# A change to a kernel

A Trainium2 kernel in Tile for eight cores. Each change is traced through the code before it is run; then its result is given, and at the end why.

## The inputs

From the reference program:

~~~python
kernel_name = 'mk_seq_preln_d1_jaxref_r8_30cbd6'
_drawn_inputs = setup_float32
def setup_float32(seed: int=0):
    np.random.seed(seed)
    _w = jnp.asarray
    def _L0_attn_setup():
        import jax, jax.numpy as jnp
        import numpy as np
        DIM = 128
        B, N = (8, 512)
        EPS = 1e-06
        key = jax.random.key(0)
        k1, k2, k3, k4 = jax.random.split(key, 4)
        x = jax.random.normal(k1, (B, N, DIM), dtype=jnp.float32)
        s = 1.0 / np.sqrt(DIM)
        W_qkv = jax.random.uniform(k2, (3 * DIM, DIM), jnp.float32, -s, s)
        W_out = jax.random.uniform(k3, (DIM, DIM), jnp.float32, -s, s)
        b_out = jax.random.uniform(k4, (DIM,), jnp.float32, -s, s)
        return {'x': x, 'W_qkv': W_qkv, 'W_out': W_out, 'b_out': b_out}
    _L0_attn_in = _L0_attn_setup()
    def _L0_ffn_setup():
        import math
        import jax, jax.numpy as jnp
        from jax import lax
        import numpy as np
        E = 16
        K = 2
        CF = 1.25
        key = jax.random.key(0)
        k0, k1, k2, k3, k4 = jax.random.split(key, 5)
        B, S, D, H = (2, 256, 128, 128)
        scale = 0.02
        return {'x': jax.random.normal(k0, (B, S, D), dtype=jnp.float32), 'router_w': jax.random.normal(k1, (D, E), dtype=jnp.float32) * scale, 'gate_w': jax.random.normal(k2, (E, D, H), dtype=jnp.float32) * scale, 'up_w': jax.random.normal(k3, (E, D, H), dtype=jnp.float32) * scale, 'down_w': jax.random.normal(k4, (E, H, D), dtype=jnp.float32) * scale}
    _L0_ffn_in = _L0_ffn_setup()
    _d = {'L0_attn_x': _L0_attn_in['x'], 'L0_attn_W_qkv': _L0_attn_in['W_qkv'], 'L0_attn_W_out': _L0_attn_in['W_out'], 'L0_attn_b_out': _L0_attn_in['b_out'], 'L0_ffn_router_w': _L0_ffn_in['router_w'], 'L0_ffn_gate_w': _L0_ffn_in['gate_w'], 'L0_ffn_up_w': _L0_ffn_in['up_w'], 'L0_ffn_down_w': _L0_ffn_in['down_w']}
    _x0 = _d['L0_attn_x']
    _d['L0_attn_x'] = jax.random.normal(jax.random.fold_in(jax.random.key(0), 1), (16, 256, 128), dtype=_x0.dtype)
    del _x0
    return _d
def setup_float32(seed=0):
    import zlib
    import numpy as np
    out = dict(_drawn_inputs(seed))
    spreads = {}
    factors = {'L0_ffn_router_w': 8.0, 'L0_ffn_gate_w': 8.0, 'L0_ffn_up_w': 8.0, 'L0_ffn_down_w': 8.0}
    for name, (base, spread) in spreads.items():
        noise = np.random.default_rng([zlib.crc32(name.encode()), seed]).standard_normal(out[name].shape)
        drawn = base * np.exp(spread * noise) if base else spread * noise
        out[name] = jnp.asarray(drawn.astype(out[name].dtype))
    for name, factor in factors.items():
        out[name] = (out[name] * factor).astype(out[name].dtype)
    return out
def setup_inputs():
    return {k: jnp.asarray(v).astype(jnp.bfloat16) for k, v in setup_float32(0).items()}
~~~

## The kernel

This version passes the check below.

~~~python
import itertools
import struct
import concourse.bass as bass
import concourse.tile as tile
from concourse import mybir
from concourse.libnrt import CoreAddress, get_dma_mask_from_physical
from concourse.replica_groups import logical_to_physical_core_id
F32 = mybir.dt.float32
BF16 = mybir.dt.bfloat16
AF = mybir.ActivationFunctionType
OP = mybir.AluOpType
AX = mybir.AxisListType
ET = mybir.EngineType
D = 128
E = 16
CAP = 640.0
OUT = 3
EPS_HI = struct.unpack("<f", struct.pack("<I", struct.unpack("<I", struct.pack("<f", 1e-6))[0] & 0xFFFF0000))[0]
ALL = ("core_a", "core_b", "hbm")
def input_shard_spec():
    return {"L0_attn_x": (ALL, None, None)}
def kernel(tc: tile.TileContext, ins: dict, outs: list) -> None:
    nc = tc.nc
    x_d = ins["L0_attn_x"]
    wqkv_d = ins["L0_attn_W_qkv"]
    wout_d = ins["L0_attn_W_out"]
    bout_d = ins["L0_attn_b_out"]
    rw_d = ins["L0_ffn_router_w"]
    gw_d = ins["L0_ffn_gate_w"]
    uw_d = ins["L0_ffn_up_w"]
    dw_d = ins["L0_ffn_down_w"]
    out = outs[0]
    V, S, G, T = nc.vector, nc.scalar, nc.gpsimd, nc.tensor
    with (
        tc.sbuf_pool(name="const", bufs=1) as cp,
        tc.sbuf_pool(name="work", bufs=1) as wp,
        tc.sbuf_pool(name="moe", bufs=3) as mp,
        tc.psum_pool(name="psR", bufs=1) as pr_,
        tc.psum_pool(name="psA", bufs=1, reuse_waits="tile") as pa,
        tc.manual_schedule(engines={ET.PE, ET.Activation, ET.DVE, ET.Pool, ET.SP}),
    ):
        x_sb = wp.tile([128, 2, 2, D], BF16, name="x_sb")
        nc.sync.dma_start(
            out=x_sb[:].rearrange("p b j d -> p b (j d)"),
            in_=x_d[:, :, :].rearrange("b (p j) d -> p b (j d)", j=2),
        )
        wout = cp.tile([128, D], BF16, name="wout")
        S.dma_start(out=wout[:], in_=wout_d[:, :])
        wqkv = cp.tile([128, 3, D], BF16, name="wqkv")
        nc.sync.dma_start(out=wqkv[:], in_=wqkv_d[:, :].rearrange("(c e) d -> e c d", c=3))
        bout = cp.tile([128, D], BF16, name="bout")
        nc.sync.dma_start(out=bout[:], in_=bout_d[:].partition_broadcast(128))
        rw = cp.tile([128, E], BF16, name="rw")
        nc.sync.dma_start(out=rw[:], in_=rw_d[:, :])
        gw = cp.tile([128, E, D], BF16, name="gw")
        uw = cp.tile([128, E, D], BF16, name="uw")
        dw = cp.tile([128, E, D], BF16, name="dw")
        for h in range(2):
            s = slice(8 * h, 8 * h + 8)
            nc.sync.dma_start(out=gw[:, s, :], in_=gw_d[s, :, :].rearrange("e d h -> d e h"))
            nc.sync.dma_start(out=uw[:, s, :], in_=uw_d[s, :, :].rearrange("e d h -> d e h"))
        nc.sync.dma_start(out=dw[:], in_=dw_d[:, :, :].rearrange("e d h -> d e h"))
        S.preload_act_table(AF.Sqrt)
        idb = cp.tile([128, 128], BF16, name="idb")
        eps1 = cp.tile([128, 1], F32, name="eps1")
        ones = cp.tile([128, 128], BF16, name="ones")
        mean_w = cp.tile([128, 128], BF16, name="mean_w")
        tri = cp.tile([128, 2, 128], BF16, name="tri")
        sel = cp.tile([8, 8], BF16, name="sel")
        vo = wp.tile([128, 4, 130], BF16, name="vo")
        V.memset(eps1[:], 1e-5)
        onef = cp.tile([1, 128], F32, name="onef")
        V.memset(onef[:], 1.0)
        eps6 = cp.tile([1, 2], BF16, name="eps6")
        V.memset(eps6[:, 0:1], EPS_HI)
        V.memset(eps6[:, 1:2], 1e-6 - EPS_HI)
        V.memset(ones[:], 1.0)
        V.memset(tri[:], 1.0)
        V.memset(mean_w[:], 1.0 / D)
        V.memset(sel[:], 1.0)
        V.memset(vo[:, :, 128:129], 1.0)
        G.affine_select(
            out=idb[:], in_=ones[:], pattern=[[1, 128]], base=0, channel_multiplier=-1,
            compare_op=OP.is_equal, fill=0.0,
        )
        x4 = x_sb[:].rearrange("p b j d -> p (b j) d")
        def bank(tag, shape, dt, name):
            return pa.tile(shape, dt, name=name, tag=tag)
        warm = pa.tile([128, 128], F32, name="warm", tag="W")
        def spin(n):
            for _ in range(n):
                T.matmul(warm[:], lhsT=ones[:], rhs=ones[:], start=True, stop=True)
        spin(24)
        def ln_sqrt(mv, rs, b):
            S.activation(out=rs[:, 2 * b:2 * b + 2, :], in_=mv[:, :, 1:2], func=AF.Sqrt, bias=eps1[:])
        def ln_apply(mv, rs, src, dst, b):
            V.reciprocal(out=rs[:, 2 * b:2 * b + 2, :], in_=rs[:, 2 * b:2 * b + 2, :])
            for j in range(2):
                t = 2 * b + j
                V.tensor_scalar(
                    out=dst[:, t, :], in0=src[:, t, :], scalar1=mv[:, j, 0:1], scalar2=rs[:, t, :],
                    op0=OP.subtract, op1=OP.mult,
                )
        B2 = range(2)
        rs1 = wp.tile([128, 4, 1], F32, name="rs1")
        xn = wp.tile([128, 4, D], BF16, name="xn")
        xnT = wp.tile([128, 4, 128], BF16, name="xnT")
        k_sb = wp.tile([128, 4, 128], BF16, name="k_sb")
        qT = wp.tile([128, 512], BF16, name="qT")
        kvw = wp.tile([128, 2, 130], BF16, name="kvw")
        wT_ps = pr_.tile([128, 3, 128], BF16, name="wT_ps", tag="rA")
        wT = cp.tile([128, 4, 128], BF16, name="wT")
        wvo_ps = pa.tile([128, 128], F32, name="wvo_ps", tag="V0")
        def bn(src, st, b):
            for j in range(2):
                V.bn_stats(out=st[:, j, :], in_=src[:, 2 * b + j, :])
        def aggr(st, mv):
            for j in range(2):
                V.bn_aggr(out=mv[:, j, :], in_=st[:, j, :])
        st1 = [wp.tile([128, 2, 6], F32, name=f"st1{b}") for b in B2]
        mv1 = [wp.tile([128, 2, 2], F32, name=f"mv1{b}") for b in B2]
        bn(x4, st1[0], 0)
        aggr(st1[0], mv1[0])
        bn(x4, st1[1], 1)
        T.transpose(wT_ps[:, 2, :], wout[:], idb[:])
        T.transpose(wT_ps[:, 0, :], wqkv[:, 0, :], idb[:])
        T.transpose(wT_ps[:, 1, :], wqkv[:, 1, :], idb[:])
        spin(4)
        ln_sqrt(mv1[0], rs1, 0)
        S.copy(out=wT[:, 3, :], in_=wT_ps[:, 2, :])
        S.copy(out=wT[:, 0:2, :], in_=wT_ps[:, 0:2, :])
        ln_apply(mv1[0], rs1, x4, xn, 0)
        aggr(st1[1], mv1[1])
        T.matmul(wvo_ps[:], lhsT=wqkv[:, 2, :], rhs=wT[:, 3, :], start=True, stop=True)
        ln_sqrt(mv1[1], rs1, 1)
        idf = cp.tile([128, 128], F32, name="idf")
        G.tensor_copy(out=idf[:], in_=idb[:])
        rwf = cp.tile([128, E], F32, name="rwf")
        G.tensor_copy(out=rwf[:], in_=rw[:])
        xb = wp.tile([128, 4, D], F32, name="xb")
        for b in B2:
            G.tensor_tensor(
                out=xb[:, 2 * b:2 * b + 2, :], in0=x4[:, 2 * b:2 * b + 2, :],
                in1=bout[:].unsqueeze(1).broadcast_to([128, 2, D]), op=OP.add,
            )
        for i in range(2):
            G.affine_select(
                out=tri[:, i, :], in_=tri[:, i, :], pattern=[[1, 128]], base=0, channel_multiplier=-1,
                compare_op=OP.is_gt if i == 0 else OP.is_ge, fill=0.0,
            )
        strict, incl = tri[:, 0, :], tri[:, 1, :]
        pid = nc.sync.partition_id()
        G.affine_select(
            out=sel[:], in_=sel[:], pattern=[[1, 8]], base=0, channel_multiplier=-1, compare_op=OP.is_gt, fill=0.0
        )
        selc = cp.tile([8, 1], BF16, name="selc")
        nc.sync.dma_start(out=selc[:], in_=sel[:, bass.ds(pid, 1)])
        pert = cp.tile([1, 4, E], F32, name="pert")
        G.iota(pert[:], pattern=[[0, 4], [1, E]], base=0, channel_multiplier=0, allow_small_or_imprecise_dtypes=True)
        G.tensor_scalar(out=pert[:], in0=pert[:], scalar1=-2.0e-6, scalar2=0.0, op0=OP.mult, op1=OP.add)
        every = [wp.tile([128, 8, 2, D], BF16, name=f"every{b}") for b in B2]
        cm_ps = pr_.tile([128, E], F32, name="cm_ps", tag="rA")
        rwc = cp.tile([128, E], F32, name="rwc")
        v_ps, num_ps, xnT_ps = [], [], []
        def xn_transpose(b):
            xnT_ps.append(bank(f"X{b}", [128, 2, 128], BF16, f"xnT_ps{b}"))
            for j in range(2):
                T.transpose(xnT_ps[b][:, j, :], xn[:, 2 * b + j, :], idb[:])
        k_ps, q_ps = [], []
        def keys(b):
            k_ps.append(bank(f"V{b}", [128, 2, 128], F32, f"k_ps{b}"))
            for j in range(2):
                T.matmul(k_ps[b][:, j, :], lhsT=xnT[:, 2 * b + j, :], rhs=wT[:, 1, :], start=True, stop=True)
        def relu_k(b):
            V.tensor_scalar(
                out=k_sb[:, 2 * b:2 * b + 2, :], in0=k_ps[b][:], scalar1=0.0, scalar2=1e-6, op0=OP.max, op1=OP.add
            )
        def values(b):
            v_ps.append(bank(f"X{b}", [128, 2, 128], F32, f"v_ps{b}"))
            for j in range(2):
                T.matmul(v_ps[b][:, j, :], lhsT=xnT[:, 2 * b + j, :], rhs=wT[:, 2, :], start=True, stop=True)
        def queries(b):
            q_ps.append(bank(f"Q{b}", [128, 256], F32, f"q_ps{b}"))
            T.matmul(
                q_ps[b][:], lhsT=wT[:, 0, :], rhs=xnT[:, 2 * b:2 * b + 2, :].rearrange("p t c -> p (t c)"),
                start=True, stop=True,
            )
        def v_evac(b):
            S.copy(out=vo[:, 2 * b:2 * b + 2, 0:128], in_=v_ps[b][:])
        def key_value(b):
            kvw_ps = bank(f"V{b}", [128, 129], F32, f"kvw_ps{b}")
            for j in range(2):
                T.matmul(kvw_ps[:], lhsT=k_sb[:, 2 * b + j, :], rhs=vo[:, 2 * b + j, 0:129], start=(j == 0), stop=(j == 1))
            S.copy(out=kvw[:, b, 0:129], in_=kvw_ps[:])
        def den_eps(b):
            n = bank(f"Q{b}", [128, 2, 256], F32, f"num_ps{b}")
            num_ps.append(n)
            for j in range(2):
                for i in range(2):
                    T.matmul(
                        n[:, j, 128:129], lhsT=ones[0:1, :], rhs=eps6[:, i:i + 1],
                        start=(i == 0 and j == 0), stop=False, skip_group_check=True,
                    )
        def numerator(b):
            for j in range(2):
                t = 2 * b + j
                T.matmul(
                    num_ps[b][:, j, 0:129], lhsT=qT[:, 128 * t:128 * t + 128], rhs=kvw[:, b, 0:129],
                    start=False, stop=True, skip_group_check=True,
                )
        xn_transpose(0)
        S.copy(out=wT[:, 2, :], in_=wvo_ps[:])
        V.tensor_copy(out=xnT[:, 0:2, :], in_=xnT_ps[0][:])
        ln_apply(mv1[1], rs1, x4, xn, 1)
        spin(3)
        T.matmul(cm_ps[:], lhsT=mean_w[:], rhs=rw[:], start=True, stop=True)
        keys(0)
        relu_k(0)
        values(0)
        queries(0)
        V.tensor_scalar(out=qT[:, 0:256], in0=q_ps[0][:], scalar1=0.0, scalar2=1e-6, op0=OP.max, op1=OP.add)
        V.tensor_tensor(out=rwc[:], in0=rwf[:], in1=cm_ps[:], op=OP.subtract)
        xn_transpose(1)
        v_evac(0)
        S.copy(out=xnT[:, 2:4, :], in_=xnT_ps[1][:])
        spin(2)
        key_value(0)
        den_eps(0)
        queries(1)
        keys(1)
        numerator(0)
        values(1)
        S.activation(out=qT[:, 256:512], in_=q_ps[1][:], func=AF.Relu)
        G.tensor_scalar(out=qT[:, 256:512], in0=qT[:, 256:512], scalar1=1e-6, scalar2=None, op0=OP.add)
        x1 = wp.tile([128, 4, D], F32, name="x1")
        z = wp.tile([128, 4, 1], F32, name="z")
        rs2 = wp.tile([128, 4, 1], F32, name="rs2")
        xn2 = wp.tile([128, 4, D], BF16, name="xn2")
        xTf = wp.tile([128, 4, 128], F32, name="xTf")
        xTb = wp.tile([128, 512], BF16, name="xTb")
        lgc = pr_.tile([128, 8, E], F32, name="lgc", tag="rA")
        lg, cnt_ps = lgc[:, 0:4, :], lgc[0:1, 4:8, :].rearrange("p (b k) e -> p b (k e)", b=2)
        def recip_den(b):
            s = slice(2 * b, 2 * b + 2)
            V.reciprocal(out=z[:, s, :], in_=num_ps[b][:, :, 128:129])
        def x1_transpose(b):
            ps = bank(f"X{b}", [128, 2, 128], F32, f"x1T{b}")
            for j in range(2):
                T.transpose(ps[:, j, :], x1[:, 2 * b + j, :], idf[:])
            return ps
        def logits(b):
            for t in (2 * b, 2 * b + 1):
                T.matmul(
                    lgc[:, t, :], lhsT=xTf[:, t, :], rhs=rwc[:], start=False, stop=True, skip_group_check=True
                )
        def xn2_transpose(b):
            xT = bank(f"Q{b}", [128, 2, 128], BF16, f"xT{b}")
            for j in range(2):
                T.transpose(xT[:, j, :], xn2[:, 2 * b + j, :], idb[:])
            return xT
        def residual1(t):
            V.scalar_tensor_tensor(
                out=x1[:, t, :], in0=num_ps[t // 2][:, t % 2, 0:128], scalar=z[:, t, :], in1=xb[:, t, :],
                op0=OP.mult, op1=OP.add,
            )
        T.matmul(
            lg, lhsT=onef[:], rhs=pert[:].rearrange("p t e -> p (t e)"), start=True, stop=False, skip_group_check=True
        )
        recip_den(0)
        relu_k(1)
        v_evac(1)
        key_value(1)
        den_eps(1)
        spin(4)
        numerator(1)
        residual1(0)
        residual1(1)
        st2 = [wp.tile([128, 2, 6], F32, name=f"st2{b}") for b in B2]
        mv2 = [wp.tile([128, 2, 2], F32, name=f"mv2{b}") for b in B2]
        bn(x1, st2[0], 0)
        aggr(st2[0], mv2[0])
        recip_den(1)
        ps0 = x1_transpose(0)
        ln_sqrt(mv2[0], rs2, 0)
        residual1(2)
        V.reciprocal(out=rs2[:, 0:2, :], in_=rs2[:, 0:2, :])
        residual1(3)
        bn(x1, st2[1], 1)
        aggr(st2[1], mv2[1])
        S.copy(out=xTf[:, 0:2, :], in_=ps0[:])
        spin(10)
        for t, tag in ((2, "X1"), (3, "V1")):
            ps1 = bank(tag, [128, 128], F32, f"x1T{t}")
            T.transpose(ps1[:], x1[:, t, :], idf[:])
            S.copy(out=xTf[:, t, :], in_=ps1[:])
        G.tensor_scalar(
            out=xn2[:, 0, :], in0=x1[:, 0, :], scalar1=mv2[0][:, 0, 0:1], scalar2=rs2[:, 0, :],
            op0=OP.subtract, op1=OP.mult,
        )
        GP, UP, SG, US = {}, {}, {}, {}
        gbanks, ubanks = itertools.cycle(("V0", "W", "Q0")), itertools.cycle(("X0", "V1", "X1", "Q1"))
        def project(ps, w, e, b):
            c = slice(0, 512) if b is None else slice(256 * b, 256 * b + 256)
            T.matmul(ps[:, c], lhsT=w[:, e, :], rhs=xTb[:, c], start=True, stop=True, skip_group_check=True)
        def gate(e, b=None):
            if e not in GP:
                GP[e] = bank(next(gbanks), [128, 512], F32, f"g_ps{e}")
            project(GP[e], gw, e, b)
        def up(e, b=None):
            if e not in UP:
                UP[e] = bank(next(ubanks), [128, 512], F32, f"u_ps{e}")
            project(UP[e], uw, e, b)
        logits(0)
        ln_sqrt(mv2[1], rs2, 1)
        V.tensor_scalar(
            out=xn2[:, 1, :], in0=x1[:, 1, :], scalar1=mv2[0][:, 1, 0:1], scalar2=rs2[:, 1, :],
            op0=OP.subtract, op1=OP.mult,
        )
        xT0 = xn2_transpose(0)
        logits(1)
        S.copy(out=xTb[:, 0:256], in_=xT0[:].rearrange("p t c -> p (t c)"))
        S.preload_act_table_set("silu_and_others")
        gate(0, 0)
        up(0, 0)
        ln_apply(mv2[1], rs2, x1, xn2, 1)
        xT1 = xn2_transpose(1)
        gate(1, 0), up(1, 0)
        gate(2, 0), up(2, 0)
        m8 = wp.tile([128, 4, 8], F32, name="m8")
        for t in range(4):
            V.max(out=m8[:, t, :], in_=lgc[:, t, :])
        V.tensor_copy(out=xTb[:, 256:512], in_=xT1[:].rearrange("p t c -> p (t c)"))
        h_all = wp.tile([128, E, 512], BF16, name="h_all")
        hw = wp.tile([128, 4, E, 128], BF16, name="hw")
        WB = wp.tile([128, 4, E, 128], BF16, name="WB")
        def silu(e):
            SG[e] = mp.tile([128, 512], BF16, name="sg", bufs=6)
            S.activation(out=SG[e][:], in_=GP[e][:], func=AF.Silu)
        def evac(e):
            US[e] = mp.tile([128, 512], BF16, name="us", bufs=4)
            S.copy(out=US[e][:], in_=UP[e][:])
        def mul(eng, e):
            u = US[e] if e in US else UP[e]
            eng.tensor_tensor(out=h_all[:, e, :], in0=u[:], in1=SG[e][:], op=OP.mult)
        def weigh(eng, t, a, b):
            eng.tensor_tensor(
                out=hw[:, t, a:b, :], in0=h_all[:, a:b, 128 * t:128 * t + 128], in1=WB[:, t, a:b, :], op=OP.mult
            )
        oh = wp.tile([128, 4, 2, E], BF16, name="oh")
        oht = oh[:].rearrange("p t k e -> p t (k e)")
        dl = wp.tile([128, 4, E + 1], F32, name="dl")
        th = wp.tile([128, 4, E + 1], F32, name="th")
        om = wp.tile([128, 4, E + 1], F32, name="om")
        r = wp.tile([128, 4, E + 1], F32, name="r")
        w2 = wp.tile([128, 4, 1], F32, name="w2")
        zn = wp.tile([128, 4, 1], F32, name="zn")
        zs = wp.tile([128, 4, 1], F32, name="zs")
        xz = wp.tile([128, 2, D], BF16, name="xz")
        ohe = wp.tile([128, 4, 2, E], F32, name="ohe")
        wk = wp.tile([128, 4, 2, E], F32, name="wk")
        wmf = wp.tile([128, OUT], F32, name="wmf")
        sc = wp.tile([128, OUT, D], BF16, name="sc")
        wm = wp.tile([128, 8, 4, 2], BF16, name="wm")
        wr = wp.tile([8, 8, 128], BF16, name="wr")
        cntf = wp.tile([1, 2, 32], BF16, name="cntf")
        allc = wp.tile([8, 2, 32], BF16, name="allc")
        V.tensor_tensor(
            out=oh[:], in0=lg.unsqueeze(2).broadcast_to([128, 4, 2, E]),
            in1=m8[:, :, 0:2].unsqueeze(3).broadcast_to([128, 4, 2, E]), op=OP.is_equal,
        )
        V.tensor_tensor(out=dl[:, :, E:E + 1], in0=m8[:, :, 1:2], in1=m8[:, :, 0:1], op=OP.subtract)
        V.tensor_tensor(
            out=dl[:, :, 0:E], in0=lg, in1=m8[:, :, 0:1].broadcast_to([128, 4, E]), op=OP.subtract
        )
        V.tensor_tensor(out=dl[:], in0=dl[:], in1=rs2[:].broadcast_to([128, 4, E + 1]), op=OP.mult)
        gate(0, 1)
        silu(0)
        for b in B2:
            for j in range(2):
                T.matmul(
                    cnt_ps[:, b, :], lhsT=ones[:, 0:1], rhs=oht[:, 2 * b + j, :], start=False, stop=(j == 1),
                    skip_group_check=True,
                )
        V.tensor_copy(out=cntf[:], in_=cnt_ps)
        up(0, 1)
        S.activation(out=th[:], in_=dl[:], func=AF.Tanh, scale=0.5)
        gate(1, 1)
        silu(1)
        up(1, 1), gate(2, 1)
        silu(2)
        with tc.collective(replica_groups=[list(range(8))], shared_outs=[allc[:]], sems=1) as cc:
            (recv,) = cc.sems
            inc = cc.remote_dma_broadcast_einops(
                allc[:].rearrange("p b f -> p (b f)"), cntf[:].rearrange("p b f -> p (b f)"), remote_sem=recv,
                repeat="R p f -> S (R p) f",
            )
            cc.wait_inc(recv, inc, acquire=[allc[:]])
        G.tensor_scalar(out=om[:], in0=th[:], scalar1=-1.0, scalar2=1.0, op0=OP.mult, op1=OP.add)
        G.tensor_scalar(out=w2[:], in0=th[:, :, E:E + 1], scalar1=1.0, scalar2=None, op0=OP.add)
        G.tensor_tensor(out=ohe[:, :, 1, :], in0=oh[:, :, 1, :], in1=w2[:].broadcast_to([128, 4, E]), op=OP.mult)
        G.tensor_copy(out=ohe[:, :, 0, :], in_=oh[:, :, 0, :])
        mul(V, 0)
        V.reciprocal(out=r[:, :, E:E + 1], in_=om[:, :, E:E + 1])
        G.tensor_tensor(
            out=ohe[:, :, 1, :], in0=ohe[:, :, 1, :], in1=r[:, :, E:E + 1].broadcast_to([128, 4, E]), op=OP.mult
        )
        gate(3)
        silu(3)
        cum_ps = pr_.tile([128, 2, 2, 32], F32, name="cum_ps", tag="rA")
        ohv = oh[:].rearrange("p (b j) k e -> p b j (k e)", b=2)
        def acc(o, l, rhs, first=False, last=False):
            T.matmul(o, lhsT=l, rhs=rhs, start=first, stop=last, skip_group_check=True)
        acc(cum_ps[:], strict, ohv[:, :, 1:2, :].broadcast_to([128, 2, 2, 32]), first=True)
        acc(cum_ps[:, :, 0, :], strict, ohv[:, :, 0, :])
        acc(cum_ps[:, :, 1, :], incl, ohv[:, :, 0, :])
        for j in range(2):
            acc(cum_ps[:, 1, :, :], ones[:], ohv[:, 0, j:j + 1, :].broadcast_to([128, 2, 32]))
        for b in B2:
            acc(
                cum_ps[:].rearrange("p b j f -> p (b j) f"), selc[:].broadcast_to([8, 128]),
                allc[:, b:b + 1, :].broadcast_to([8, 4, 32]), last=(b == 1),
            )
        mul(V, 1)
        V.scalar_tensor_tensor(
            out=wk[:].rearrange("p t k e -> p t (k e)"), in0=cum_ps[:].rearrange("p b j f -> p (b j) f"), scalar=CAP,
            in1=ohe[:].rearrange("p t k e -> p t (k e)"), op0=OP.is_lt, op1=OP.mult,
        )
        V.tensor_tensor(
            out=wm[:].rearrange("p l t g -> p t g l"),
            in0=wk[:, :, 0, :].rearrange("p t (g l) -> p t g l", g=2),
            in1=wk[:, :, 1, :].rearrange("p t (g l) -> p t g l", g=2), op=OP.add,
        )
        G.tensor_tensor(out=wmf[:], in0=wk[:, 3, 0, 0:OUT], in1=wk[:, 3, 1, 0:OUT], op=OP.add)
        gate(4)
        silu(4)
        up(2, 1)
        mul(V, 2)
        up(3), gate(5)
        evac(3)
        mul(G, 3)
        silu(5)
        V.reciprocal(out=r[:, :, 0:E], in_=om[:, :, 0:E])
        wr_ps = pr_.tile([8, 8, 128], BF16, name="wr_ps", tag="rA")
        for l in range(8):
            T.transpose(wr_ps[:, l, :], wm[:, l, :, :].rearrange("p t g -> p (t g)"), idb[:])
        V.tensor_copy(out=wr[:], in_=wr_ps[:])
        for g in range(2):
            for t in range(4):
                row = 2 * t + g
                lo = OUT if (t, g) == (3, 0) else 0
                nc.sync.dma_start(
                    out=WB[:, t, 8 * g + lo:8 * g + 8, :].rearrange("p e c -> p (e c)"),
                    in_=wr[row:row + 1, lo:8, :].rearrange("o l c -> o (l c)").unsqueeze(1).broadcast_to(
                        [1, 128, 128 * (8 - lo)]
                    ),
                )
        up(5), up(4)
        evac(5)
        mul(G, 5)
        mul(V, 4)
        V.tensor_reduce(out=zn[:], in_=r[:, :, 0:E], axis=AX.X, op=OP.add)
        gate(6)
        silu(6)
        up(6)
        mul(V, 6)
        V.tensor_scalar(out=zn[:], in0=zn[:], scalar1=2.0, scalar2=-16.0, op0=OP.mult, op1=OP.add)
        G.tensor_tensor(out=xz[:], in0=x1[:, 0:2, :], in1=zn[:, 0:2, :].broadcast_to([128, 2, D]), op=OP.mult)
        gate(7)
        silu(7)
        up(7), gate(8)
        silu(8)
        mul(V, 7)
        up(8)
        V.reciprocal(out=zs[:], in_=zn[:])
        mul(V, 8)
        gate(9)
        silu(9)
        up(9), gate(10)
        silu(10)
        mul(V, 9)
        up(10), gate(11)
        silu(11)
        o_ps = [None] * 4
        def down(t, a, z, first=False, last=False):
            for e in range(a, z):
                T.matmul(
                    o_ps[t][:], lhsT=hw[:, t, e, :], rhs=dw[:, e, :], start=(first and e == a), stop=(last and e == z - 1),
                    skip_group_check=True,
                )
        def finish(t):
            S.mul(every[t // 2][:, 0, t % 2, :], o_ps[t][:], zs[:, t, :])
        def finish_add(t):
            V.scalar_tensor_tensor(
                out=every[t // 2][:, 0, t % 2, :], in0=o_ps[t][:], scalar=zs[:, t, :], in1=x1[:, t, :], op0=OP.mult, op1=OP.add
            )
        def residual_in(t):
            T.matmul(o_ps[t][:], lhsT=idb[:], rhs=xz[:, t, :], start=False, stop=False, skip_group_check=True)
        weigh(G, 0, 0, 5)
        mul(V, 10)
        weigh(V, 0, 5, 8)
        up(11), gate(12)
        evac(11)
        mul(G, 11)
        silu(12)
        weigh(V, 1, 0, 8)
        up(12), gate(13)
        silu(13)
        mul(V, 12)
        up(13), gate(14)
        evac(13)
        silu(14)
        o_ps[0] = pr_.tile([128, 128], F32, name="o_ps0", tag="rA")
        up(14), gate(15)
        SG[15] = mp.tile([128, 512], BF16, name="sg", bufs=6)
        US[15] = mp.tile([128, 512], BF16, name="us", bufs=4)
        mul(G, 13)
        weigh(G, 2, 0, 3)
        weigh(G, 3, 4, 8)
        weigh(G, 3, 8, 10)
        weigh(V, 2, 3, 8)
        mul(V, 14)
        up(15)
        for b in B2:
            c = slice(256 * b, 256 * b + 256)
            S.activation(out=SG[15][:, c], in_=GP[15][:, c], func=AF.Silu)
            S.copy(out=US[15][:, c], in_=UP[15][:, c])
        def mul_last(b):
            c = slice(256 * b, 256 * b + 256)
            V.tensor_tensor(out=h_all[:, 15, c], in0=US[15][:, c], in1=SG[15][:, c], op=OP.mult)
        for t in (1, 2):
            o_ps[t] = bank(next(gbanks), [128, 128], F32, f"o_ps{t}")
        o_ps[3] = bank(next(ubanks), [128, 128], F32, "o_ps3")
        out3 = bank(next(ubanks), [128, 4, 128], F32, "out3")
        def outputs(a, z):
            for e in range(a, z):
                T.matmul(
                    out3[:, e, :], lhsT=h_all[:, e, 384:512], rhs=dw[:, e, :], start=True, stop=True,
                    skip_group_check=True,
                )
        def weigh_outputs(a, z):
            for e in range(a, z):
                S.mul(sc[:, e, :], out3[:, e, :], wmf[:, e:e + 1])
        def add_outputs(a, z):
            for e in range(a, z):
                T.matmul(o_ps[3][:], lhsT=idb[:], rhs=sc[:, e, :], start=(e == 0), stop=False, skip_group_check=True)
        down(0, 0, 8, first=True)
        residual_in(0)
        down(1, 0, 8, first=True)
        residual_in(1)
        mul_last(0)
        down(2, 3, 8, first=True)
        outputs(0, OUT)
        weigh_outputs(0, OUT)
        weigh(V, 0, 8, 12)
        weigh(V, 0, 12, 16)
        down(0, 8, 12)
        down(0, 12, 16, last=True)
        finish(0)
        weigh(V, 1, 8, 12)
        weigh(V, 1, 12, 16)
        down(2, 0, 3)
        down(1, 8, 12)
        down(1, 12, 16, last=True)
        finish(1)
        add_outputs(0, OUT)
        mul_last(1)
        weigh(V, 3, OUT, 4)
        weigh(V, 2, 8, 12)
        down(2, 8, 12)
        down(3, OUT, 8)
        weigh(V, 2, 12, 16)
        down(2, 12, 16, last=True)
        weigh(V, 3, 10, 12)
        down(3, 8, 12)
        weigh(V, 3, 12, 16)
        finish_add(2)
        down(3, 12, 16, last=True)
        finish_add(3)
        parts = [(0, 0, 1), (0, 1, 1), (1, 0, 1), (1, 1, 1)]
        with tc.collective(
            replica_groups=[list(range(8))], shared_outs=[ev[:, 1:, :, :] for ev in every], sems=4
        ) as cc:
            for arm in tc.SwitchCoreId([ET.Pool], n=128):
                rank = arm.logical % 8
                phys = [
                    logical_to_physical_core_id(arm.logical - rank + q, arm.node_id_4) for q in range(8)
                ]
                masks = [get_dma_mask_from_physical(p, phys[0]) for p in phys]
                peer = CoreAddress.from_physical(phys[0])
                if rank == 0:
                    cc.wait_entry_barrier(synchronizes=[])
                for i, (b, j, n) in enumerate(parts):
                    if rank > 0:
                        cc.remote_dma(
                            every[b][:, rank, j:j + n, :].rearrange("p j d -> p (j d)"),
                            every[b][:, 0, j:j + n, :].rearrange("p j d -> p (j d)"),
                            remote_sem=cc.sems[i], pid=peer.pnc, routing_id=peer.rid, dma_engine_mask=masks[rank],
                        )
                    else:
                        cc.wait_inc(
                            cc.sems[i], sum(bin(m).count("1") for m in masks[1:]),
                            acquire=[every[b][:, 1:, j:j + n, :]],
                        )
        o_v = out[:, :, :].rearrange("(r b) (p j) d -> b p r (j d)", b=2, j=2)
        def store(eng, b, r0, r1):
            eng.dma_start(out=o_v[b][:, r0:r1, :], in_=every[b][:, r0:r1, :, :].rearrange("p r j d -> p r (j d)"))
        for arm in tc.SwitchCoreId([ET.SP], n=128):
            if arm.logical % 8 == 0:
                store(nc.sync, 0, 0, 1)
                store(nc.sync, 0, 1, 8)
                store(nc.sync, 1, 0, 1)
                store(nc.sync, 1, 1, 8)
~~~

## The check

Each version is built for the chip and then run in the instruction-level simulator with its race detector on. The run must end, and the outputs must be finite and agree with the reference within bounds. A version can fail by a data race, a semaphore race, a deadlock, NaN or inf, wrong values, a read of memory that it has not written, or a refusal by the build. The simulator fills memory that was never written with NaN and refuses most reads of bytes that still belong to an earlier tile. Tile gives a tile its slot at its first write; tiles of one tag take their slots in the order in which the code first writes them, while other ready work may be reordered; a deadlock over slots is found when the kernel is built.

## Change 1, to the kernel above

~~~diff
--- before.py
+++ after.py
@@ -14,7 +14,7 @@
 D = 128
 E = 16
 CAP = 640.0
-OUT = 3
+OUT = 2
 EPS_HI = struct.unpack("<f", struct.pack("<I", struct.unpack("<I", struct.pack("<f", 1e-6))[0] & 0xFFFF0000))[0]
 ALL = ("core_a", "core_b", "hbm")
 def input_shard_spec():
@@ -564,12 +564,12 @@
         finish(1)
         add_outputs(0, OUT)
         mul_last(1)
-        weigh(V, 3, OUT, 4)
         weigh(V, 2, 8, 12)
         down(2, 8, 12)
-        down(3, OUT, 8)
         weigh(V, 2, 12, 16)
         down(2, 12, 16, last=True)
+        weigh(V, 3, OUT, 4)
+        down(3, OUT, 8)
         weigh(V, 3, 10, 12)
         down(3, 8, 12)
         weigh(V, 3, 12, 16)
~~~

### Trace

1. The diff, hunk by hunk.
 - Hunk 1: `OUT = 3` becomes `OUT = 2`. It touches the shapes of `wmf` and `sc`, the slices of `wk` feeding `wmf`, `lo` in the `WB` DMA loop for row (t=3, g=0), `outputs`, `weigh_outputs`, `add_outputs`, `weigh(V, 3, OUT, 4)` and `down(3, OUT, 8)`.
 - Hunk 2: `weigh(V, 3, OUT, 4)` and `down(3, OUT, 8)` move behind `down(2, 12, 16, last=True)`. They touch `hw[:, 3, ...]`, `WB[:, 3, ...]` and the bank of `o_ps[3]`.

2. Coverage of token tile 3 over experts. `outputs(0, 2)` covers e = 0, 1 through `out3`, weighted by `wmf[:, 0:2]`. `weigh(V, 3, 2, 4)` writes `hw` for e = 2, 3; `weigh(G, 3, 4, 8)` and `weigh(G, 3, 8, 10)` write 4 to 9; `weigh(V, 3, 10, 12)` and `weigh(V, 3, 12, 16)` write 10 to 15. `down(3, 2, 8)`, `down(3, 8, 12)` and `down(3, 12, 16)` read 2 to 15. Every expert is counted exactly once.

3. Is `WB[:, 3, 2, :]` written before it is read? For t=3, g=0: row = 6, lo = 2. The destination is `WB[:, 3, 2:8, :]`, 6*128 = 768 elements per partition; the source is `wr[6:7, 2:8, :]`, 768 elements, broadcast to `[1, 128, 128 * 6]`. The counts agree. Row 6 is 2*3+0, matching the (t g) order of the transpose of `wm[:, l, :, :]`. Expert 2 is g=0, l=2, so the newly used slice is its weight. For g=1, lo = 0 as before. `WB[:, 3, 0:2]` stays unwritten, and no `weigh` on t=3 begins below 2.

4. Shapes of the small operands. `wmf` is [128, 2]; its inputs `wk[:, 3, 0, 0:2]` and `wk[:, 3, 1, 0:2]` are both [128, 2], on Pool and in SBUF. `sc` is [128, 2, 128] BF16. `out3` remains [128, 4, 128] F32 = 2048 bytes, one bank; only indices 0 and 1 are written and read. Space shrinks.

5. Does each accumulation in `o_ps[3]` still open once? `add_outputs(0, 2)` issues e=0 with `start=True`, then e=1 with `start=False`. The `down(3, ...)` calls all have `first=False`, and `down(3, 12, 16, last=True)` closes. On PE the order remains `add_outputs`, then all of tile 3's downs. The Trainium skill's PSUM page states that a first matmul clears the bits of its bank and the next ones add; `o_ps[3]` has its own tag and bank, so the downs of tile 2 now between its matmuls belong to another bank. To check that: gates 0 to 15 consume 16 draws over V0, W, Q0; 16 mod 3 = 1, so t=1 gets W and t=2 gets Q0. Ups consume 16 over four, so `o_ps[3]` gets X0 and `out3` gets V1. `o_ps[0]` is on rA. All are distinct.

6. Can the new order deadlock the fixed queues under `manual_schedule`? DVE order is now `mul_last(1)`, `weigh(V,2,8,12)`, `weigh(V,2,12,16)`, `weigh(V,3,2,4)`, `weigh(V,3,10,12)`, `weigh(V,3,12,16)`, `finish_add(2)`, `finish_add(3)`. PE order is down(2,8,12), down(2,12,16), down(3,2,8), down(3,8,12), down(3,12,16). Each PE group needs a DVE write earlier in DVE's queue, and `finish_add(2)` needs only a PE group that itself needs earlier DVE work. No cycle forms; the Pool weighs for 4 to 9 were queued far earlier.

7. Does tile 2 lose an input by the move? `weigh(V, 2, 8, 12)` reads `h_all[:, 8:12, 256:384]`, and `weigh(V, 2, 12, 16)` needs h of expert 15 at columns 256 to 384, written by `mul_last(1)` (256 to 512), still earlier. `down(2, 3, 8, first=True)` and `down(2, 0, 3)` keep literal 3s, paired with `weigh(G, 2, 0, 3)` and `weigh(V, 2, 3, 8)`; they are independent of `OUT`.

8. Do bank slots get reused too early? No tag draw or tile call moves or vanishes. `out3` in V1 replaces `u_ps13`, whose reader is `evac(13)`; `o_ps[3]` in X0 replaces `u_ps12`, read by `mul(V, 12)`. First writes stay in the same sequence: `outputs` before `add_outputs`.

9. Numerics: expert 2 of tile 3 moves from an F32 weight after the product to a BF16 weight before it, the same rounding path as the other experts and tiles. That is an ordinary BF16 difference.

10. Weighing: nothing found leads to failure. The riskiest new access is the read of `WB[:, 3, 2, :]` by `weigh(V, 3, 2, 4)`, closed by `lo = OUT if (t, g) == (3, 0) else 0`, which now starts the broadcast at 2. The forecast is a pass.

Verdict before the run: it passes the check (chance of passing: 96 in 100).

### Result

The version passed the check.

## Why change 1 passed

A near version read memory that it had not written, or went out of bounds:

~~~text
concourse.bass_interp.WorkerFailure: Worker process crashed during simulation: 1 (exit code 1), 2 (exit code 1), 3 (exit code 1), 4 (exit code 1), 5 (exit code 1), 6 (exit code 1), 7 (exit code 1), 8 (exit code 1)
Worker 1 raised RuntimeError: Attempt to read data for sbuf tensor hw_384 (id: 54) accessed memory that's uninitialized
(The other workers' errors are in this exception's `raised`, and on stderr.)
~~~

From that version to this one:

~~~diff
--- before.py
+++ after.py
@@ -569,6 +569,6 @@
         weigh(V, 2, 12, 16)
         down(2, 12, 16, last=True)
+        weigh(V, 3, OUT, 4)
         down(3, OUT, 8)
-        weigh(V, 3, OUT, 4)
         weigh(V, 3, 10, 12)
         down(3, 8, 12)
~~~

The place most easily broken is expert 2 of token tile 3, which this change moves from the `outputs` path to the `hw` path. `down(3, OUT, 8)` now reads `hw[:, 3, 2:8, :]`. Experts 4 to 7 are written by `weigh(G, 3, 4, 8)`; experts 2 and 3 come from `weigh(V, 3, OUT, 4)` alone. That call stands in program order before the matmuls, so Tile sees a write followed by a read and makes PE wait for DVE. The weights it needs exist too: `lo = OUT if (t, g) == (3, 0) else 0` starts the `WB` broadcast at expert 2.

In the near version the only difference is that `down(3, OUT, 8)` precedes `weigh(V, 3, OUT, 4)`. Its matmuls then name `hw[:, 3, 2:4, :]` with no earlier writer, so no such dependency exists. The message names `hw_384` as uninitialized; that the bytes are experts 2 and 3 of tile 3 is likely, since the message gives no indices, but those are the only `hw` slices whose order differs. The rule, a read must follow its write in the code for Tile to order it, comes from Tile's tracking of read-after-write dependencies; the message shows the result.

The trace in hindsight. The forecast was right. Steps 2 and 6 come nearest to the cause: step 2 names the writers of experts 2 to 15, and step 6 lists `weigh(V,3,2,4)` on DVE and `down(3,2,8)` on PE, each PE group needing "a DVE write earlier in DVE's queue". That does not close the risk the near version shows: the order within DVE's queue and within PE's queue is the same there, and no step says that `weigh(V, 3, OUT, 4)` stands before `down(3, OUT, 8)` in the code. The trace put the riskiest access at `WB[:, 3, 2, :]`, one link earlier in the same chain. Step 5's bank draws recount: 16 gates leave W and Q0, 16 ups leave X0 and V1. Step 8 is right that `u_ps13` and `u_ps12` precede `out3` and `o_ps[3]`. The pass settles the deadlock and space doubts for this build; no chip run is shown.

To carry over. When a slice moves from one compute path to another by a constant, find the call that writes each newly read slice and check that it stands before the reading call in the code, since Tile makes a read wait only for a write that stands before it in the code.
